# A change to a kernel

A Trainium2 kernel in raw Bass. Each change is traced through the code before it is run; then its result is given, and at the end why.

## The inputs

The reference program's inputs, by name, type and shape:

~~~text
x: float32 [4, 512, 512]
ctx_1024: float32 [4, 512, 256]
L0_xattn_in_proj_w: float32 [512, 256]
L0_xattn_conv_w: float32 [512, 4]
L0_xattn_conv_b: float32 [512]
L0_xattn_x_proj_w: float32 [48, 512]
L0_xattn_dt_proj_w: float32 [512, 16]
L0_xattn_dt_proj_b: float32 [512]
L0_xattn_A_log: float32 [512, 16]
L0_xattn_D: float32 [512]
L0_ffn_wa: float32 [512, 16]
L0_ffn_rg: float32 [16, 512, 256]
L0_ffn_rgb: float32 [16, 256]
L0_ffn_rw1: float32 [16, 512, 256]
L0_ffn_rb1: float32 [16, 256]
L0_ffn_rw2: float32 [16, 256, 512]
L0_ffn_rb2: float32 [16, 512]
L0_ffn_sg: float32 [2, 512, 256]
L0_ffn_sgb: float32 [2, 256]
L0_ffn_sw1: float32 [2, 512, 256]
L0_ffn_sb1: float32 [2, 256]
L0_ffn_sw2: float32 [2, 256, 512]
L0_ffn_sb2: float32 [2, 512]
~~~

## The kernel

This version passes the check below. Parts that the changes do not touch are left out, as marked.

~~~python
from contextlib import ExitStack
import concourse.bass as bass
from concourse import mybir
F32 = mybir.dt.float32
F32R = mybir.dt.float32r
I32 = mybir.dt.int32
U32 = mybir.dt.uint32
ALU = mybir.AluOpType
ACT = mybir.ActivationFunctionType
AX_X = mybir.AxisListType.X
P = 128
BANK = 512
B, L, D = 4, 512, 512
DM, DI, DS, DR, DC = 256, 512, 16, 16, 4
E, SH, F, TOPK = 16, 2, 256, 2
T = B * L
NT = T // P
LT = L // P
EC = DI // P
KC = D // P
MC = DM // P
FC = F // P
STEPS = B * DS
NBLK = (T * TOPK + E * (P - 1)) // P
SLOTS = 4
RING = 4
CROWS = 8
AHEAD = 3
KSPLIT = 2
GROUP = NT // 2
XD = DR + 2 * DS
EPS = 1e-5
def kernel_body(nc, x, ctx_t, in_proj_t, conv_w, conv_b, x_proj_t, dt_proj_t, dt_b,
# ... lines 34 to 37 left out
    with ExitStack() as ctx:
        def sb(name, shape, dt=F32):
            return ctx.enter_context(nc.sbuf_tensor(name, shape, dt))
        def sem(name):
            return ctx.enter_context(nc.semaphore(name))
        ps = ctx.enter_context(nc.psum_tensor("ps", [P, 8, BANK], F32))
        r0 = sb("r0", [P, 10240])
        with ExitStack() as first:
            mem = first.enter_context(nc.sbuf_tensor("mem", [P, 3 * EC * T], F32))
            acc = first.enter_context(nc.sbuf_tensor("acc", [P, NT, DI], F32))
# ... lines 48 to 51 left out
        def view(region, start, *shape):
            n = 1
            for s in shape:
                n *= s
            v = region[:, start:start + n]
            if len(shape) == 2:
                v = v.rearrange("p (a b) -> p a b", b=shape[1])
            if len(shape) == 3:
                v = v.rearrange("p (a b c) -> p a b c", b=shape[1], c=shape[2])
            return v
# ... lines 62 to 72 left out
        PROJ_BANK = (0, 1, 4, 5)
        DT_BANK = (6, 7)
        TURN_BANK = ((0, 1, 4, 5), (0, 1, 4, 5), (0, 1, 4, 5), (6, 7, 4, 5))
        decay = view(r0, 0, 2, EC, L)
        state = view(r0, 4096, 2, EC, L)
        dbu_t = view(ru, 0, 2, LT, DI)
        cb = view(ru, 4096, CROWS, L)
        A_TILES = range(LT - 1)
        Y_BANK = 4
        xb = (view(r0, 8192, LT, D), view(r0, 0, LT, D))
        xn = (view(r0, 6144, LT, D), view(r0, 2048, LT, D))
        gate = view(r0, 4096, EC, L)
        SIDE_BANK = (4, 5, 6, 7)
# ... lines 86 to 91 left out
        sup_head, sup_rest = (v.rearrange("p (s k f) -> p s k f", s=SH, k=KC) for v in (sup_head_all, sup_rest_all))
        sdown_head, sdown_rest = (v.rearrange("p (s c d) -> p s c d", s=SH, c=FC) for v in (sdown_head_all, sdown_rest_all))
        sy_raw = view(rt, UPS + DOWNS, SH * FC, L)
        sy_head, sy_rest = (view(region, UPS + DOWNS, SH * FC, L) for region in (split_d, split_t))
        gates_of = (view(rd, UPS + DOWNS, EC, L), gate, gate, gate)
        GATE_BANK = ((0, 1, 2, 3), SIDE_BANK, SIDE_BANK, SIDE_BANK)
# ... lines 98 to 101 left out
        up_w = view(r0, 0, SLOTS, UP)
        xg = view(r0, 10240 - RING * D, RING, D)
        B1_AT = EC * T - E // 2 * D
        B2_AT = B1_AT + E * 2 * F
# ... lines 106 to 112 stand in the diff
        hg = view(mem, LATE_AT + 4 * D + 4 * F, 2, F)
        hy = view(mem, LATE_AT + 4 * D + 6 * F, 2, F)
        ident = sb("ident", [P, P])
        before = sb("before", [P, P])
# ... lines 117 to 128 left out
        sbg_sb = sb("sbg_sb", [P, SH, FC])
        sb1_sb = sb("sb1_sb", [P, SH, FC])
        sb2_sb = sb("sb2_sb", [P, SH, D])
        stats = sb("stats", [P, 4, 6])
        meanvar = sb("meanvar", [P, 4, 2])
# ... lines 134 to 144 stand in the diff
        topi = sb("topi", [P, NT, 8], U32)
        topf = sb("topf", [P, NT, TOPK])
        cnt_blk = sb("cnt_blk", [P, E])
        wsum = sb("wsum", [P, NT])
        row_i = sb("row_i", [P, P], I32)
        row_f = sb("row_f", [P, P])
        iota_f = sb("iota_f", [P, 48])
        tok_i = sb("tok_i", [P, NT], I32)
        tok_f = sb("tok_f", [P, NT])
        pad_f = sb("pad_f", [P, 1])
        unused = sb("unused", [P, 1])
# ... lines 156 to 158 left out
        slot_blk = sb("slot_blk", [P, TOPK, NT])
        slot_id = sb("slot_id", [P, TOPK, NT])
        row_hot = view(r0, 8192, 2, GROUP, P)
        with ExitStack() as listing:
            blk_val = listing.enter_context(nc.sbuf_tensor("blk_val", [P, 2, GROUP, 2 * NBLK], F32))
# ... lines 164 to 170 stand in the diff
        full = sb("full", [P, E, E])
        nblk = sb("nblk", [P, E])
# ... lines 173 to 175 left out
        picked = sb("picked", [P, TOPK, NT, E])
        y_sb = (sg[:, 0], sg[:, 1], sb2_sb[:, 0], sb2_sb[:, 1])
        scores = (hot[:].rearrange("p k t e -> p (k t e)")[0:E], picked[:].rearrange("p k t e -> p (k t e)")[0:E])
# ... lines 179 to 182 left out
        blk_f = sb("blk_f", [P, NBLK])
        blk_e = sb("blk_e", [P, NBLK], I32)
        blk_new = sb("blk_new", [P, NBLK])
# ... lines 186 to 190 left out
        UPS_SPLIT = KSPLIT * 2 * F
        up_head = view(acc_again, 0, 2, UPS_SPLIT)
# ... lines 193 to 198 stand in the diff
        consts_zeroed consts_made dskip_made nega_made
        proj_ready conv_first conv_tap conv_done u_ready
        xd_ready xd_copied bc_ready bc_copied dt_ready relu_made abs_made exp_made onep_made lost_made
# ... lines 202 to 214 stand in the diff
        hb_ready hg_ready hy_ready hyt_ready hyt_copied o_ready yb_ready y_ready y_even y_odd
        """.split()
        S = {n: sem(n) for n in names}
        def tile(tensor, t):
            return tensor[:, bass.ds(t, 1)].rearrange("p o n -> p (o n)")
        def since(eng, semaphore, count):
            if not (isinstance(count, int) and count <= 0):
# ... lines 222 to 225 left out
        def up_weights(slot_j, first, last):
            return up_w[:, bass.ds(slot_j, 1), first * 2 * F:last * 2 * F].rearrange("p o n -> p (o n)")
# ... lines 228 to 232 left out
        def _(sp):
# ... lines 234 to 282 left out
            def load(weights, r_weights, loaded, j, r):
                e = sp.value_load(blk_e[0:1, ds(j, 1)], min_val=0, max_val=E - 1)
                new = sp.value_load(blk_load[0:1, ds(j, 1)], min_val=0, max_val=1)
                slot_j = sp.value_load(blk_slot[0:1, ds(j, 1)], min_val=0, max_val=SLOTS - 1)
# ... lines 287 to 318 left out
        def _(pool):
# ... lines 320 to 324 left out
            pool.memset(minus_half[:], -0.5).then_inc(s["consts_zeroed"], 1)
            pool.wait_ge(s["consts_zeroed"], 5)
            pool.affine_select(out=ident[:], in_=ident[:], compare_op=ALU.not_equal, fill=1.0, base=0,
                               pattern=[[-1, P]], channel_multiplier=1).then_inc(s["consts_made"], 1)
            pool.affine_select(out=one_pass(before[:]), in_=ones[:], compare_op=ALU.is_gt, fill=0.0, base=0,
                               pattern=[[1, P]], channel_multiplier=-1).then_inc(s["consts_made"], 1)
            pool.tensor_copy(row_f[:], row_i[:]).then_inc(s["consts_made"], 1)
            pool.iota(tok_i[:], [[P, NT]], base=0, channel_multiplier=1).then_inc(s["consts_made"], 1)
            pool.iota(half_i[:], [[16, (NBLK + 3) // 2], [0, 2]], base=-16, channel_multiplier=0).then_inc(s["consts_made"], 1)
            pool.tensor_copy(iota_f[:], row_i[:, 0:48]).then_inc(s["consts_made"], 1)
            pool.wait_ge(s["consts_made"], 6)
            pool.dma_start(xn_dram[T:T + P, :], no_rows).then_inc(s["pad_stored"], 16)
            pool.dma_start(out[T:T + P, :], no_rows).then_inc(s["pad_stored"], 16)
            pool.tensor_copy(tok_f[:], tok_i[:]).then_inc(s["consts_made"], 1)
            pool.tensor_copy(half_f[:], half_i[:]).then_inc(s["consts_made"], 1)
            pool.wait_ge(s["consts_made"], 8)
            pool.tensor_scalar(early_f[:], tok_f[:], float(T), 1.0, ALU.subtract, ALU.mult).then_inc(s["consts_made"], 1)
            pool.tensor_scalar(pad_f[:], tok_f[:, 0:1], float(T), 1.0, ALU.add, ALU.mult).then_inc(s["consts_made"], 1)
            pool.wait_ge(s["loaded_scan"], 16 * 5)
            for b in range(B):
                pool.wait_ge(s["u_ready"], EC * (b + 1))
                for ec in range(EC):
                    pool.tensor_scalar(d_u[:, b, ec], u[:, b, ec], dskip_sb[:, ec:ec + 1], 1.0,
                                       ALU.mult, ALU.mult).then_inc(s["dskip_made"], 1)
            def rstd_first(b):
                pool.wait_ge(s["ln1_var"], b + 1)
# ... lines 351 to 357 stand in the diff
                for ec in range(0, EC, 2):
                    pool.wait_ge(s["state_ready"], EC * k + ec + 2)
                    pool.tensor_tensor(state[:, k % 2, ec:ec + 2], state[:, k % 2, ec:ec + 2], c, ALU.mult).then_inc(
                        s["weighed"], 1)
            def rest(to, value, head, made):
                pool.tensor_tensor(one_pass(to), value, head, ALU.subtract).then_inc(s[made], 1)
            def weight_rests(c):
# ... lines 365 to 367 left out
                    rest(sup_rest_all[:, cols], sup_raw[:, cols], sup_head_all[:, cols], "wr_made")
                else:
# ... lines 370 to 376 stand in the diff
                    pool.wait_ge(s["wah_made"], 1)
                    rest(wa_rest[:], wa_raw[:], wa_head[:], "war_made")
# ... lines 379 to 381 left out
            def rstd_second(b):
                pool.wait_ge(s["ln2_var"], b + 1)
                pool.tensor_tensor(rstd2[:], var_eps2[:], minus_half[:], ALU.pow).then_inc(s["ln2_rstd"], 1)
            def base(b):
                for lt in range(LT):
                    t = b * LT + lt
                    pool.wait_ge(s["xn_ready"], t + 1)
# ... lines 389 to 394 stand in the diff
            rstd_second(1)
            rstd_first(2)
# ... lines 397 to 402 left out
            def store_base(t):
                pool.wait_ge(s["so_added"], t + 1)
                pool.dma_start(out[t * P:(t + 1) * P, :], acc[:, t]).then_inc(s["early_stored" if t < NT // 2 else "late_stored"], 16)
            for t in range(NT - LT):
                store_base(t)
            pool.wait_ge(s["ids_ready"], 1)
# ... lines 409 to 444 left out
        def _(act):
# ... lines 446 to 598 left out
            def hidden_heads(i):
                q = i % (SH * FC)
                act.wait_ge(s["sy_ready"], i + 1)
                act.copy(one_pass(sy_head[:, q]), sy_raw[:, q]).then_inc(s["syh_made"], 1)
# ... lines 603 to 637 left out
            hidden_heads(6)
            gelu(8)
            hidden_heads(7)
# ... lines 641 to 647 left out
            hidden_heads(8)
            hidden_heads(9)
            for i in range(10, 16):
# ... lines 651 to 662 stand in the diff
                since(act, s["h_ready"], j - 1)
                act.copy(one_pass(up_head[:, r % 2]), up_weights(slot_j, 0, KSPLIT)).then_inc(s["uph_made"], 1)
            def hidden_gate(j, half):
                act.wait_ge(s["hb_ready"], j + 1)
                act.activation(hg[:, half], hb[:, half, 0:F], ACT.Gelu).then_inc(s["hg_ready"], 1)
            def turn_hidden(j, half):
                act.wait_ge(s["hyt_ready"], j + 1)
                since(act, s["o_ready"], j - 1)
                act.copy(hyt[:, half], ps[:, 2 + half, 0:F]).then_inc(s["hyt_copied"], 1)
# ... lines 672 to 674 left out
            def step(j, round_, r):
                if not isinstance(j, int) or j + 2 < NBLK:
                    weight_head(j + 2, (r + 2) % RING, round_ + (r + 2) // RING)
                    turn_tokens(j + 2, r % 2)
                hidden_gate(j, r % 2)
                if not isinstance(j, int) or j >= 2:
# ... lines 681 to 692 stand in the diff
                for r in range(RING):
                    step(RING * jj + r, jj, r)
# ... lines 695 to 699 left out
        def _(dve):
            s = S
            for i in range(NT):
                dve.wait_ge(s["conv_first"], i + 1)
                c, ec = conv[:, i % 4], i % EC
                for back in range(1, DC):
                    if back > 1:
                        dve.wait_ge(s["conv_tap"], (DC - 2) * i + back - 1)
                    dve.scalar_tensor_tensor(
                        out=c[:, back:L], in0=ps[:, PROJ_BANK[i % 4], 0:L - back],
                        scalar=convw_sb[:, ec, DC - 1 - back:DC - back], in1=c[:, back:L],
                        op0=ALU.mult, op1=ALU.add).then_inc(s["conv_done" if back == DC - 1 else "conv_tap"], 1)
# ... lines 712 to 742 left out
                dve.tensor_scalar(var_eps[:], meanvar[:, :, 1], EPS, None, ALU.add).then_inc(s["ln1_var"], 1)
# ... lines 744 to 775 left out
            def scans(k):
                half = k % 2
                for ec in range(0, EC, 2):
# ... lines 779 to 781 left out
                    dve.tensor_tensor_scan(state[:, half, ec:ec + 2].rearrange("p e l -> p (e l)"),
                                           decay[:, half, ec:ec + 2].rearrange("p e l -> p (e l)"),
                                           ps[:, ec:ec + 2].rearrange("p e l -> p (e l)"), 0.0, ALU.mult,
                                           ALU.add).then_inc(s["state_ready"], 2)
            def turned_product(k):
# ... lines 787 to 791 left out
                dve.tensor_scalar(dbu_t[:, k % 2, LT - 1], du_t[:, t], bc[:, t, DR + k % DS:DR + k % DS + 1], 1.0,
                                  ALU.mult, ALU.mult, accum_out=unused[:]).then_inc(s["dbut_made_v"], 1)
# ... lines 794 to 797 left out
            for k in range(STEPS):
                if k >= 1:
# ... lines 800 to 813 stand in the diff
                    dve.bn_aggr(meanvar2[:, lt], stats2[:, lt]).then_inc(s["ln2_aggr"], 1)
            def normed(b):
                dve.wait_ge(s["ln2_aggr"], LT * (b + 1))
                dve.tensor_scalar(var_eps2[:], meanvar2[:, :, 1], EPS, None, ALU.add).then_inc(s["ln2_var"], 1)
                dve.wait_ge(s["ln2_rstd"], b + 1)
                if b == 0:
                    dve.wait_ge(s["y_turned"], EC * STEPS)
# ... lines 821 to 824 left out
                for lt in range(LT):
                    dve.tensor_scalar(xn[b % 2][:, lt], acc[:, b * LT + lt], meanvar2[:, lt, 0:1], rstd2[:, lt:lt + 1],
                                      ALU.subtract, ALU.mult).then_inc(s["xn_ready"], 1)
            def token_rests(b):
                for lt in range(LT):
# ... lines 830 to 832 left out
                    dve.tensor_tensor(one_pass(x_rest[b % 2][:, :, cols]), ps[:, SIDE_BANK[lt]].rearrange("p (k n) -> p k n", n=P),
                                      x_head[b % 2][:, :, cols], ALU.subtract).then_inc(s["xr_made"], 1)
            def hidden_rests(i):
                q = i % (SH * FC)
                dve.wait_ge(s["syh_made"], i + 1)
                dve.tensor_tensor(one_pass(sy_rest[:, q]), sy_raw[:, q], sy_head[:, q], ALU.subtract).then_inc(s["syr_made"], 1)
            def hidden_shared(i):
                q = i % (SH * FC)
                dve.wait_ge(s["sg_ready"], i + 1)
                since(dve, s["so_ready"], LT * (i // (SH * FC)))
                dve.scalar_tensor_tensor(out=sy_raw[:, q], in0=ps[:, 2 * (i % 2) + 1],
                                         scalar=sb1_sb[:, q // FC, q % FC:q % FC + 1], in1=sg[:, i % 2],
                                         op0=ALU.add, op1=ALU.mult).then_inc(s["sy_ready"], 1)
            def add_shared(b, tiles):
                for lt in tiles:
                    t = b * LT + lt
                    dve.wait_ge(s["so_ready"], t + 1)
                    dve.wait_ge(s["base_ready"], t + 1)
                    dve.tensor_tensor(acc[:, t], ps[:, 6 + lt % 2], acc[:, t], ALU.add).then_inc(s["so_added"], 1)
            def pick_experts():
                dve.wait_ge(s["consts_made"], 10)
                dve.wait_ge(s["aff_ready"], 1)
                for t in range(NT):
                    dve.max(top[:, t], aff[:, t]).then_inc(s["top_made"], 1)
                dve.wait_ge(s["top_made"], NT)
                for t in range(NT):
                    dve.max_index(topi[:, t], top[:, t], aff[:, t]).then_inc(s["top_made"], 1)
# ... lines 860 to 862 left out
                every_e = iota_f[:, 0:E].unsqueeze(1).to_broadcast([P, NT, E])
                for k in range(TOPK):
                    dve.tensor_tensor(hot[:, k], every_e, topf[:, :, k:k + 1].to_broadcast([P, NT, E]),
                                      ALU.is_equal).then_inc(s["hot_made"], 1)
                dve.wait_ge(s["hot_made"], TOPK)
                dve.tensor_tensor(one_pass(member[:]), hot[:, 0], hot[:, 1], ALU.add).then_inc(s["member_made"], 1)
            def weigh_pairs():
                dve.tensor_tensor(wsum[:], top[:, :, 0], top[:, :, 1], ALU.add).then_inc(s["wsum_made"], 1)
# ... lines 871 to 873 left out
                for k in range(TOPK):
                    dve.tensor_tensor(weight[:, k], top[:, :, k], wsum[:], ALU.mult).then_inc(s["weights_ready"], 1)
            def place_pairs():
# ... lines 877 to 886 left out
                dve.tensor_tensor(slot_base[:], blk_end[:], nblk[:], ALU.subtract).then_inc(s["base_made"], 1)
                dve.wait_ge(s["base_made"], 1)
                dve.wait_ge(s["rank_ready"], 1)
                dve.scalar_tensor_tensor(out=place[:], in0=slot_base[:].unsqueeze(1).to_broadcast([P, NT, E]),
                                         scalar=float(P), in1=ps[:, SIDE_BANK[1], 0:NT * E].rearrange("p (t e) -> p t e", e=E),
                                         op0=ALU.mult, op1=ALU.add).then_inc(s["place_made"], 1)
                dve.wait_ge(s["place_made"], 1)
                for k in range(TOPK):
                    dve.tensor_tensor(picked[:, k], hot[:, k], place[:], ALU.mult).then_inc(s["picked_made"], 1)
                dve.wait_ge(s["picked_made"], TOPK)
                dve.tensor_reduce(slot_f[:], picked[:], AX_X, ALU.add).then_inc(s["slotf_made"], 1)
# ... lines 898 to 902 left out
                dve.tensor_copy(slot_row[:], slot[:]).then_inc(s["slotrow_made"], 1)
                dve.wait_ge(s["slotrow_made"], 1)
                dve.tensor_tensor(slot_blk[:], slot_f[:], slot_row[:], ALU.subtract).then_inc(s["slotrow_made"], 1)
                dve.tensor_tensor(slot_id[:], early_f[:].unsqueeze(1).to_broadcast([P, TOPK, NT]), slot_row[:],
                                  ALU.subtract).then_inc(s["slotrow_made"], 1)
                dve.wait_ge(s["slotrow_made"], 2)
                dve.tensor_scalar(slot_blk[:], slot_blk[:], 1.0 / P, None, ALU.mult).then_inc(s["slotrow_made"], 1)
            def spread_pairs(g):
                k, tiles = g // 2, slice(g % 2 * GROUP, (g % 2 + 1) * GROUP)
                dve.wait_ge(s["slotrow_made"], 4)
                dve.wait_ge(s["weights_ready"], TOPK)
                since(dve, s["group_listed"], g - 1)
                dve.tensor_tensor(row_hot[:, g % 2], row_f[:].unsqueeze(1).to_broadcast([P, GROUP, P]),
                                  slot_row[:, k, tiles].unsqueeze(2).to_broadcast([P, GROUP, P]),
                                  ALU.is_equal).then_inc(s["rowhot_made"], 1)
                since(dve, s["blkval_made"], 2 * g)
                dve.tensor_tensor(blk_hot, iota_f[:, 0:NBLK].unsqueeze(1).to_broadcast([P, GROUP, NBLK]),
                                  slot_blk[:, k, tiles].unsqueeze(2).to_broadcast([P, GROUP, NBLK]),
                                  ALU.is_equal).then_inc(s["blkhot_made"], 1)
                dve.wait_ge(s["blkhot_made"], g + 1)
                for o, value in enumerate((slot_id, weight)):
                    dve.tensor_tensor(blk_val[:, g % 2, :, o * NBLK:(o + 1) * NBLK], blk_hot,
                                      value[:, k, tiles].unsqueeze(2).to_broadcast([P, GROUP, NBLK]),
                                      ALU.mult).then_inc(s["blkval_made"], 1)
            def list_ids():
                dve.wait_ge(s["ids_listed"], 1)
                dve.tensor_scalar(ids[:], ps[:, SIDE_BANK[0], 0:NBLK], pad_f[:, 0:1], None, ALU.add).then_inc(s["ids_ready"], 1)
                dve.tensor_copy(row_w[:], ps[:, SIDE_BANK[0], NBLK:2 * NBLK]).then_inc(s["ids_ready"], 1)
            def list_blocks():
                dve.wait_ge(s["blkval_made"], 2 * 2 * TOPK)
                dve.tensor_tensor(blk_cmp[:], blk_end[:].unsqueeze(1).to_broadcast([P, NBLK, E]),
                                  iota_f[:, 0:NBLK].unsqueeze(2).to_broadcast([P, NBLK, E]), ALU.is_le).then_inc(s["blkc_made"], 1)
                dve.wait_ge(s["blkc_made"], 1)
                dve.tensor_reduce(blk_f[:], blk_cmp[:], AX_X, ALU.add).then_inc(s["blkc_made"], 1)
                dve.wait_ge(s["blkc_made"], 2)
                dve.tensor_scalar(blk_e[:], blk_f[:], float(E - 1), None, ALU.min).then_inc(s["blkc_made"], 1)
                dve.wait_ge(s["blkc_made"], 3)
                dve.memset(blk_new[:, 0:1], 1.0).then_inc(s["new_made"], 1)
# ... lines 941 to 949 stand in the diff
                dve.wait_ge(s["run_made"], 1)
                rounds = (E - 1) // SLOTS
                turn = iota_f[:, SLOTS:SLOTS * rounds + 1:SLOTS]
                dve.tensor_tensor(blk_cmp[:, :, 0:rounds], blk_run[:].unsqueeze(2).to_broadcast([P, NBLK, rounds]),
                                  turn.unsqueeze(1).to_broadcast([P, NBLK, rounds]), ALU.is_ge).then_inc(s["run_made"], 1)
                dve.wait_ge(s["run_made"], 2)
                dve.tensor_reduce(blk_f[:], blk_cmp[:, :, 0:rounds], AX_X, ALU.add).then_inc(s["run_made"], 1)
                dve.wait_ge(s["run_made"], 3)
                dve.scalar_tensor_tensor(out=blk_slot[:], in0=blk_f[:], scalar=-float(SLOTS), in1=blk_run[:],
                                         op0=ALU.mult, op1=ALU.add).then_inc(s["blocks_ready"], 1)
            every, early, late = range(LT), range(LT // 2), range(LT // 2, LT)
            gate_and_add(0, every)
# ... lines 962 to 972 stand in the diff
            hidden_rests(1)
            hidden_shared(3)
# ... lines 975 to 978 left out
            add_shared(0, every)
            gate_and_add(2, early)
            hidden_shared(4)
            gate_and_add(2, late)
            hidden_shared(5)
# ... lines 984 to 1022 left out
            def weight_rest(j, half):
                slot_j = dve.value_load(blk_slot[0:1, ds(j, 1)], min_val=0, max_val=SLOTS - 1)
                dve.wait_ge(s["uph_made"], j + 1)
                dve.tensor_tensor(one_pass(up_rest[:, half]), up_weights(slot_j, 0, KSPLIT), up_head[:, half],
                                  ALU.subtract).then_inc(s["upr_made"], 1)
# ... lines 1028 to 1031 left out
            def hidden_bias(j, half):
# ... lines 1033 to 1036 left out
                dve.tensor_tensor(hb[:, half], ps[:, half], tile(b1_all, e), ALU.add).then_inc(s["hb_ready"], 1)
            def hidden(j, half):
# ... lines 1039 to 1041 left out
                dve.tensor_tensor(hy[:, half], hg[:, half], hb[:, half, F:2 * F], ALU.mult).then_inc(s["hy_ready"], 1)
            def add_bias(j, r, round_):
                e = expert_of(j)
                if not isinstance(j, int) or j >= RING:
                    wait_apart(dve, s["y_odd" if r % 2 else "y_even"], 16 * (RING // 2 * round_ + r // 2 - 1))
                dve.wait_ge(s["o_ready"], j + 1)
                dve.tensor_tensor(y_sb[r], ps[:, 6 + r % 2], tile(b2_all, e), ALU.add).then_inc(s["yb_ready"], 1)
            def step(j, round_, r):
                hidden_bias(j, r % 2)
                if not isinstance(j, int) or 0 < j < NBLK - 1:
                    token_rest(j + 1, (r + 1) % 2)
                if not isinstance(j, int) or j >= 2:
                    add_bias(j - 2, (r - 2) % RING, round_ + (r - 2) // RING)
# ... lines 1055 to 1065 stand in the diff
                if j == 2:
                    dve.wait_ge(s["loaded_b2"], 16 * 2)
# ... lines 1068 to 1076 left out
        def _(pe):
            s = S
            def project_in(b):
                pe.wait_ge(s[f"ctx_{b}"], 16)
                for ec in range(EC):
                    i = b * EC + ec
                    since(pe, s["conv_done"], i - 3)
                    for mc in range(MC):
                        mm = pe.matmul(ps[:, PROJ_BANK[i % 4]], inp_sb[:, mc, ec * P:(ec + 1) * P],
                                       ctx_sb[:, mc, b * L:(b + 1) * L], start=(mc == 0), stop=(mc == MC - 1))
                    mm.then_inc(s["proj_ready"], 1)
            def project_x(b):
                pe.wait_ge(s["u_ready"], EC * (b + 1))
                since(pe, s["xd_copied"], b)
                for ec in range(EC):
                    mm = pe.matmul(ps[0:XD, 2], xproj_sb[:, ec, :], u[:, b, ec],
                                   start=(ec == 0), stop=(ec == EC - 1))
                mm.then_inc(s["xd_ready"], 1)
            def turn_bc(b):
                pe.wait_ge(s["xd_copied"], b + 1)
                since(pe, s["bc_copied"], b)
                for i in range(LT):
                    mm = pe.transpose(ps[:, 3, i * XD:(i + 1) * XD], x_dbl[0:XD, b, i * P:(i + 1) * P], ident[0:XD, 0:XD])
# ... lines 1100 to 1106 left out
            def turn_du(b):
# ... lines 1108 to 1110 left out
                for lt in range(LT):
                    t = b * LT + lt
                    since(pe, s["dut_copied_v" if lt % 2 else "dut_copied_a"], 2 * (b - 1) + lt // 2 + 1)
                    for ec in range(EC):
                        mm = pe.transpose(ps[:, TURN_BANK[b][lt], ec * P:(ec + 1) * P], u[:, b, ec, lt * P:(lt + 1) * P], ident[:])
# ... lines 1116 to 1140 left out
            def products(k, ecs):
                pe.wait_ge(s["dbut_made_v"], k + 1)
                pe.wait_ge(s["dbut_made_a"], len(A_TILES) * (k + 1))
                for ec in ecs:
                    since(pe, s["state_ready"], EC * (k - 1) + ec + 1)
                    for lt in range(LT):
                        mm = pe.transpose(ps[:, ec, lt * P:(lt + 1) * P], dbu_t[:, k % 2, lt, ec * P:(ec + 1) * P], ident[:])
                    mm.then_inc(s["dbu_ready"], 1)
            def seed(b):
# ... lines 1150 to 1153 left out
                for lt in range(LT):
                    since(pe, s["y_drained"], LT * (b - 1) + lt + 1)
                    for ec in range(EC):
                        pe.matmul(ps[:, Y_BANK + lt, ec * P:(ec + 1) * P], d_u[:, b, ec, lt * P:(lt + 1) * P], ident[:],
                                  is_transpose=True, start=(ec == 0), stop=False)
# ... lines 1159 to 1165 stand in the diff
                                       stop=(n == DS - 1 and ec == EC - 1))
                    mm.then_inc(s["y_turned"], 1)
            def turn_gates(b):
                pe.wait_ge(s["gate_ready"], EC * (b + 1))
                since(pe, s["xr_made"], LT * b)
                since(pe, s["logits_copied"], b - 1)
                if b == 2:
                    pe.wait_ge(s["so_added"], LT)
                for lt in range(LT):
                    if b == 0:
                        pe.wait_ge(s["state_ready"], EC * (STEPS - 1) + lt // 2 * 2 + 2)
                    for ec in range(EC):
                        mm = pe.transpose(ps[:, GATE_BANK[b][lt], ec * P:(ec + 1) * P], gates_of[b][:, ec, lt * P:(lt + 1) * P], ident[:])
                    mm.then_inc(s["gt_ready"], 1)
            early, late = range(EC // 2), range(EC // 2, EC)
            pe.wait_ge(s["dut_copied_a"], 2 * (B - 1))
            pe.wait_ge(s["dut_copied_v"], 2 * (B - 1))
# ... lines 1183 to 1196 left out
            def turn_normed(b):
# ... lines 1198 to 1203 left out
                for lt in range(LT):
                    pe.wait_ge(s["xn_ready"], b * LT + lt + 1)
                    for kc in range(KC):
                        mm = pe.transpose(ps[:, SIDE_BANK[lt], kc * P:(kc + 1) * P], xn[b % 2][:, lt, kc * P:(kc + 1) * P], ident[:])
                    mm.then_inc(s["xnt_ready"], 1)
            def split_product(to, operands, first=True, last=True):
                n = len(operands)
                for i, (l_head, l_rest, r_head, r_rest) in enumerate(operands):
                    pe.matmul(to, one_pass(l_head), one_pass(r_head), start=(first and i == 0), stop=False)
                    pe.matmul(to, one_pass(l_head), one_pass(r_rest), start=False, stop=False)
                    mm = pe.matmul(to, one_pass(l_rest), one_pass(r_head), start=False,
# ... lines 1215 to 1231 left out
            def up_shared(i):
                b, q = i // (SH * FC), i % (SH * FC)
                e, fc = q // FC, q % FC
                if i == 0:
                    pe.wait_ge(s["wr_made"], len(SPLIT_AT))
                pe.wait_ge(s["xr_made"], LT * (b + 1))
                since(pe, s["sy_ready"], i - 1)
                for part in range(2):
                    col = part * F + fc * P
                    mm = split_product(ps[:, 2 * (i % 2) + part],
                                       [(sup_head[:, e, kc, col:col + P], sup_rest[:, e, kc, col:col + P],
                                         x_head[b % 2][:, kc], x_rest[b % 2][:, kc]) for kc in range(KC)])
                mm.then_inc(s["sh_ready"], 1)
            def down_shared(b, tiles=range(LT)):
                if b == 0:
                    pe.wait_ge(s["xr_made"], LT * 2)
                if b == 1:
                    pe.wait_ge(s["xr_made"], LT * B)
                for lt in tiles:
                    t = b * LT + lt
                    since(pe, s["so_added"], t - 1)
                    cols = slice(lt * P, (lt + 1) * P)
                    for q in range(SH * FC):
                        pe.wait_ge(s["syr_made"], SH * FC * b + q + 1)
                        mm = split_product(ps[:, 6 + lt % 2],
                                           [(sy_head[:, q, cols], sy_rest[:, q, cols], sdown_head[:, q // FC, q % FC],
                                             sdown_rest[:, q // FC, q % FC])], first=(q == 0), last=(q == SH * FC - 1))
                    mm.then_inc(s["so_ready"], 1)
            def count_and_rank():
                pe.wait_ge(s["member_made"], 1)
                for t in range(NT):
                    mm = pe.matmul(ps[:, SIDE_BANK[0], 0:E], one_pass(ones[:]), one_pass(member[:, t]), start=(t == 0), stop=(t == NT - 1))
                mm.then_inc(s["count_ready"], 1)
                pe.matmul(ps[:, SIDE_BANK[1], 0:NT * E], one_pass(before[:]), one_pass(member[:].rearrange("p t e -> p (t e)")), start=True, stop=False)
                for t in range(NT - 1):
                    mm = pe.matmul(ps[:, SIDE_BANK[1], (t + 1) * E:NT * E], one_pass(ones[:]),
                                   one_pass(member[:, t:t + 1]).to_broadcast([P, NT - 1 - t, E]), start=False, stop=(t == NT - 2))
                mm.then_inc(s["rank_ready"], 1)
            def list_pairs(g):
                pe.wait_ge(s["rowhot_made"], g + 1)
                pe.wait_ge(s["blkval_made"], 2 * (g + 1))
                if g == 0:
                    pe.wait_ge(s["cnt_made"], 1)
                for i in range(GROUP):
                    mm = pe.matmul(ps[:, SIDE_BANK[0], 0:2 * NBLK], row_hot[:, g % 2, i], blk_val[:, g % 2, i],
                                   start=(g == 0 and i == 0), stop=(g == 2 * TOPK - 1 and i == GROUP - 1))
                mm.then_inc(s["ids_listed" if g == 2 * TOPK - 1 else "group_listed"], 1)
# ... lines 1279 to 1286 stand in the diff
            up_shared(3)
            turn_logits(0)
            turn_normed(1)
            down_shared(0)
            turn_gates(2)
            up_shared(4)
            up_shared(5)
            logits(1)
            up_shared(6)
            turn_logits(1)
            turn_normed(2)
            up_shared(7)
            turn_gates(3)
            up_shared(8)
            up_shared(9)
# ... lines 1302 to 1305 left out
            down_shared(1, range(1))
            turn_logits(3)
            down_shared(1, range(1, 3))
# ... lines 1309 to 1316 stand in the diff
            list_pairs(3)
# ... lines 1318 to 1329 stand in the diff
                since(pe, s["xgt_copied"], 2 * (j - 1))
                for kc in range(KC):
                    mm = pe.transpose(ps[:, 4 + r % 2, kc * P:(kc + 1) * P], xg[:, r, kc * P:(kc + 1) * P], ident[:])
                mm.then_inc(s["xgt_ready"], 1)
            def up(j, r):
                slot_j = pe.value_load(blk_slot[0:1, ds(j, 1)], min_val=0, max_val=SLOTS - 1)
                pe.wait_ge(s["xgt_copied"], 2 * (j + 1))
# ... lines 1337 to 1339 left out
                split_product(ps[:, r % 2], [(xgt_head[:, r % 2, kc * P:(kc + 1) * P], xgt_rest[:, r % 2, kc * P:(kc + 1) * P],
                                              up_head[:, r % 2, kc * 2 * F:(kc + 1) * 2 * F],
# ... lines 1342 to 1348 stand in the diff
                pe.wait_ge(s["hy_ready"], j + 1)
                since(pe, s["hyt_copied"], j - 1)
                for fc in range(FC):
                    mm = pe.transpose(ps[:, 2 + r % 2, fc * P:(fc + 1) * P], hy[:, r % 2, fc * P:(fc + 1) * P], ident[:])
                mm.then_inc(s["hyt_ready"], 1)
            def down(j, r, round_):
# ... lines 1355 to 1360 stand in the diff
                                   start=(fc == 0), stop=(fc == FC - 1))
                mm.then_inc(s["o_ready"], 1)
            def step(j, round_, r):
                up(j + 1, (r + 1) % RING)
                turn_hidden(j, r)
                if not isinstance(j, int) or j + 3 < NBLK:
# ... lines 1367 to 1374 stand in the diff
                step(j, 0, j)
            with pe.Fori(1, (NBLK - 2) // RING) as jj:
# ... lines 1377 to 1380 left out
            last = NBLK - 1
            up(last, last % RING)
            turn_hidden(last - 1, (last - 1) % RING)
            down(last - 2, (last - 2) % RING, (last - 2) // RING)
            turn_hidden(last, last % RING)
            down(last - 1, (last - 1) % RING, (last - 1) // RING)
            down(last, last % RING, last // RING)
# ... lines 1388 to 1430 left out
~~~

## The check

Each version is built for the chip and then run in the instruction-level simulator with its race detector on. The run must end, and the outputs must be finite and agree with the reference within bounds. A version can fail by a data race, a semaphore race, a deadlock, NaN or inf, wrong values, a read of memory that it has not written, or a refusal by the build. The simulator fills memory that was never written with NaN and refuses most reads of bytes that still belong to an earlier tile.

## Change 1, to the kernel above

~~~diff
--- before.py
+++ after.py
@@ -106,7 +106,6 @@
         LATE_AT = B2_AT + E * D
         down_w = view(mem, 0, SLOTS, FC * D).rearrange("p s (c d) -> p s c d", c=FC)
         b2_all = view(mem, B2_AT, E, D)
-        xgt = view(mem, LATE_AT, 2, D)
         hyt = view(mem, LATE_AT + 4 * D, 2, F)
         b1_all = view(mem, B1_AT, E, 2 * F)
         hb = view(mem, LATE_AT + 2 * D, 2, 2 * F)
@@ -134,11 +133,11 @@
         rstd = sb("rstd", [P, 4])
         shift = sb("shift", [P, 4])
         var_eps = sb("var_eps", [P, 4])
+        var_eps2 = sb("var_eps2", [P, 4])
+        minus_half = sb("minus_half", [P, 4])
         stats2 = sb("stats2", [P, 4, 6])
         meanvar2 = sb("meanvar2", [P, 4, 2])
-        var_eps2 = sb("var_eps2", [P, 4])
         rstd2 = sb("rstd2", [P, 4])
-        minus_half = sb("minus_half", [P, 4])
         sg = sb("sg", [P, 2, L])
         aff = sb("aff", [P, NT, E])
         top = sb("top", [P, NT, 8])
@@ -164,7 +163,6 @@
         blk_val_again = sb("blk_val_again", [P, 2 * GROUP * 2 * NBLK])
         half_i = sb("half_i", [P, 2 * ((NBLK + 3) // 2)], I32)
         half_f = sb("half_f", [P, 2 * ((NBLK + 3) // 2)])
-        blk_bar = sb("blk_bar", [P, NBLK])
         blk_wait = sb("blk_wait", [P, NBLK], I32)
         hot = sb("hot", [P, TOPK, NT, E])
         member = sb("member", [P, NT, E])
@@ -193,6 +191,7 @@
         up_rest = view(acc_again, 2 * UPS_SPLIT, 2, UPS_SPLIT)
         xgt_head = view(blk_val_again, 0, 2, KSPLIT * P)
         xgt_rest = view(blk_val_again, 2 * KSPLIT * P, 2, KSPLIT * P)
+        xgt = picked[:].rearrange("p k t e -> p (k t e)").rearrange("p (h d) -> p h d", h=2)
         names = """
         waits_passed loaded_first loaded_scan loaded_b1 loaded_b2 loaded_shared loaded_sup loaded_sdown
         ctx_0 ctx_1 ctx_2 ctx_3
@@ -202,13 +201,13 @@
         ln_made relu_less delta_ready du_made dut_ready dut_copied_a dut_copied_v
         decay_zeroed decay_ready dbut_made_v dbut_made_a dbu_ready state_ready weighed y_turned y_drained
         cm_stored cb_0 cb_1 cb_2 cb_3 cb_4 cb_5 cb_6 cb_7
-        x_even x_odd ln1_stat ln1_aggr ln1_var ln1_rstd ln1_ready gate_ready gt_ready gated x1_ready
+        x_even x_odd ln1_stat ln1_aggr ln1_var ln1_rstd ln1_ready gate_ready gt_ready gated x1_ready weighed_last
         ln2_stat ln2_aggr ln2_var ln2_rstd xn_ready xnt_ready xnt_copied base_xn base_ready logits_ready
         xn_even_stored xn_odd_stored b2s_made
         aff_ready top_made topf_made hot_made member_made rank_ready count_ready
         cnt_made nblk_made base_made place_made picked_made slotf_made slots_ready
         wsum_made weights_ready
-        blkc_made new_made bar_made run_made blocks_ready slotrow_made rowhot_made blkhot_made blkval_made group_listed ids_listed ids_ready
+        blkc_made new_made  run_made blocks_ready slotrow_made rowhot_made blkhot_made blkval_made group_listed ids_listed ids_ready
         early_stored late_stored pad_stored
         sh_ready sg_ready sy_ready syh_made syr_made wh_made wr_made wah_made war_made xr_made scores_ready scores_copied logits_copied so_ready so_added
         uph_made upr_made xgr_made up_0 up_1 up_2 up_3 down_0 down_1 down_2 down_3 xg_0 xg_1 xg_2 xg_3 xgt_ready xgt_copied h_ready
@@ -351,7 +350,6 @@
                 since(pool, s["gate_ready"], EC * b)
                 pool.tensor_tensor(rstd[:], var_eps[:], minus_half[:], ALU.pow).then_inc(s["ln1_rstd"], 1)
             rstd_first(0)
-            pool.wait_ge(s["bc_copied"], B)
             def weigh(k):
                 pool.wait_ge(s[f"cb_{k % CROWS}"], 16 * (k // CROWS + 1))
                 c = cb[:, k % CROWS].unsqueeze(1).to_broadcast([P, 2, L])
@@ -370,7 +368,8 @@
                     cols = slice((c - 4) * HALF, (c - 3) * HALF)
                     rest(sdown_rest_all[:, cols], sdown_raw[:, cols], sdown_head_all[:, cols], "wr_made")
             for k in range(STEPS):
-                weigh(k)
+                if k + 1 < STEPS:
+                    weigh(k)
                 if k == 2 * DS:
                     pool.wait_ge(s["loaded_shared"], 16 * 4)
                     pool.tensor_tensor(sb2_sb[:, 0], sb2_sb[:, 0], sb2_sb[:, 1], ALU.add).then_inc(s["b2s_made"], 1)
@@ -389,6 +388,9 @@
                     pool.tensor_tensor(acc[:, t], acc[:, t], xn[b % 2][:, lt], ALU.add).then_inc(s["base_xn"], 1)
                     pool.wait_ge(s["base_xn"], t + 1)
                     pool.tensor_tensor(acc[:, t], acc[:, t], sb2_sb[:, 0], ALU.add).then_inc(s["base_ready"], 1)
+            for lt in range(LT):
+                pool.wait_ge(s["gated"], lt + 1)
+                pool.tensor_tensor(acc[:, lt], acc[:, lt], xb[0][:, lt], ALU.add).then_inc(s["x1_ready"], 1)
             rstd_second(0)
             rstd_first(1)
             base(0)
@@ -651,12 +653,11 @@
                 gelu(i)
                 if i > 10:
                     hidden_heads(i - 1)
-            hidden_heads(15)
             def turn_tokens(j, half):
                 act.wait_ge(s["xgt_ready"], j + 1)
                 since(act, s["h_ready"], j - 1)
                 act.copy(one_pass(xgt_head[:, half]), ps[:, 4 + half, 0:KSPLIT * P]).then_inc(s["xgt_copied"], 1)
-                act.copy(xgt[:, half, KSPLIT * P:D], ps[:, 4 + half, KSPLIT * P:D]).then_inc(s["xgt_copied"], 1)
+                act.copy(xgt[:, half], ps[:, 4 + half, KSPLIT * P:D]).then_inc(s["xgt_copied"], 1)
             def weight_head(j, r, round_):
                 slot_j = act.value_load(blk_slot[0:1, ds(j, 1)], min_val=0, max_val=SLOTS - 1)
                 act.wait_ge(s[f"up_{r}"], 16 * (round_ + 1))
@@ -681,12 +682,12 @@
                     block_result(j - 2, (r - 2) % RING)
                 turn_hidden(j, r % 2)
             act.wait_ge(s["blocks_ready"], 3)
+            turn_tokens(0, 0)
+            hidden_heads(15)
+            turn_tokens(1, 1)
             act.wait_ge(s["early_stored"], 16 * NT // 2)
             weight_head(0, 0, 0)
             weight_head(1, 1, 0)
-            act.wait_ge(s["so_ready"], NT)
-            turn_tokens(0, 0)
-            turn_tokens(1, 1)
             for j in range(RING):
                 step(j, 0, j)
             with act.Fori(1, (NBLK - 2) // RING) as jj:
@@ -800,14 +801,26 @@
                     scans(k)
                 if k + 2 < STEPS:
                     turned_product(k + 2)
+            last = STEPS - 1
+            dve.wait_ge(s[f"cb_{last % CROWS}"], 16 * (last // CROWS + 1))
+            for ec in range(0, EC, 2):
+                dve.wait_ge(s["state_ready"], EC * last + ec + 2)
+                dve.tensor_tensor(state[:, last % 2, ec:ec + 2], state[:, last % 2, ec:ec + 2],
+                                  cb[:, last % CROWS].unsqueeze(1).to_broadcast([P, 2, L]), ALU.mult).then_inc(s["weighed_last"], 1)
+            def gate_tile(t, b, lt):
+                dve.wait_ge(s["y_drained"], t + 1)
+                dve.wait_ge(s["gt_ready"], t + 1)
+                dve.tensor_tensor(acc[:, t], ps[:, GATE_BANK[b][lt]], acc[:, t], ALU.mult).then_inc(s["gated"], 1)
             def gate_and_add(b, tiles):
+                if b == 0:
+                    for lt in tiles:
+                        gate_tile(lt, 0, lt)
                 for lt in tiles:
                     t = b * LT + lt
-                    dve.wait_ge(s["y_drained"], t + 1)
-                    dve.wait_ge(s["gt_ready"], t + 1)
-                    dve.tensor_tensor(acc[:, t], ps[:, GATE_BANK[b][lt]], acc[:, t], ALU.mult).then_inc(s["gated"], 1)
-                    dve.wait_ge(s["gated"], t + 1)
-                    dve.tensor_tensor(acc[:, t], acc[:, t], xb[b % 2][:, lt], ALU.add).then_inc(s["x1_ready"], 1)
+                    if b > 0:
+                        gate_tile(t, b, lt)
+                        dve.wait_ge(s["gated"], t + 1)
+                        dve.tensor_tensor(acc[:, t], acc[:, t], xb[b % 2][:, lt], ALU.add).then_inc(s["x1_ready"], 1)
                     dve.wait_ge(s["x1_ready"], t + 1)
                     dve.bn_stats(stats2[:, lt], acc[:, t]).then_inc(s["ln2_stat"], 1)
                     dve.wait_ge(s["ln2_stat"], t + 1)
@@ -941,10 +954,7 @@
                 dve.tensor_tensor(blk_new[:, 1:NBLK], blk_e[:, 1:NBLK], blk_e[:, 0:NBLK - 1], ALU.not_equal).then_inc(s["new_made"], 1)
                 dve.wait_ge(s["new_made"], 2)
                 dve.tensor_copy(blk_load[:], blk_new[:]).then_inc(s["blocks_ready"], 1)
-                dve.scalar_tensor_tensor(out=blk_bar[:], in0=blk_f[:], scalar=float(E) - 0.5, in1=blk_new[:],
-                                         op0=ALU.is_gt, op1=ALU.max).then_inc(s["bar_made"], 1)
-                dve.wait_ge(s["bar_made"], 1)
-                dve.scalar_tensor_tensor(out=blk_wait[:], in0=blk_bar[:], scalar=16.0, in1=half_f[:, 1:NBLK + 1],
+                dve.scalar_tensor_tensor(out=blk_wait[:], in0=blk_new[:], scalar=16.0, in1=half_f[:, 1:NBLK + 1],
                                          op0=ALU.mult, op1=ALU.add).then_inc(s["blocks_ready"], 1)
                 dve.tensor_tensor_scan(blk_run[:], ones[:, 0:NBLK], blk_new[:], -1.0, ALU.mult, ALU.add).then_inc(s["run_made"], 1)
                 dve.wait_ge(s["run_made"], 1)
@@ -962,11 +972,11 @@
             normed(0)
             token_rests(0)
             first_norm(1)
+            hidden_shared(0)
             gate_and_add(1, early)
-            hidden_shared(0)
-            gate_and_add(1, late)
             hidden_shared(1)
             hidden_rests(0)
+            gate_and_add(1, late)
             normed(1)
             first_norm(2)
             hidden_shared(2)
@@ -1055,11 +1065,13 @@
                 hidden(j, r % 2)
                 if not isinstance(j, int) or j + 2 < NBLK:
                     weight_rest(j + 2, r % 2)
-            weight_rest(0, 0)
-            weight_rest(1, 1)
-            add_shared(3, every)
             token_rest(0, 0)
             token_rest(1, 1)
+            add_shared(3, range(1))
+            weight_rest(0, 0)
+            add_shared(3, range(1, 2))
+            weight_rest(1, 1)
+            add_shared(3, range(2, LT))
             for j in range(2 * RING):
                 if j == 0:
                     dve.wait_ge(s["loaded_b1"], 16 * 2)
@@ -1159,7 +1171,10 @@
             def sum_states(k, ecs):
                 n = k % DS
                 for ec in ecs:
-                    pe.wait_ge(s["weighed"], 2 * k + ec // 2 + 1)
+                    if k + 1 < STEPS:
+                        pe.wait_ge(s["weighed"], 2 * k + ec // 2 + 1)
+                    else:
+                        pe.wait_ge(s["weighed_last"], ec // 2 + 1)
                     for lt in range(LT):
                         mm = pe.matmul(ps[:, Y_BANK + lt, ec * P:(ec + 1) * P], state[:, k % 2, ec, lt * P:(lt + 1) * P],
                                        ident[:], is_transpose=True, start=False,
@@ -1279,8 +1294,8 @@
             pe.wait_ge(s["loaded_shared"], 16 * 4)
             turn_normed(0)
             up_shared(0)
+            up_shared(1)
             turn_gates(1)
-            up_shared(1)
             up_shared(2)
             pe.wait_ge(s["war_made"], 1)
             logits(0)
@@ -1309,8 +1324,8 @@
             count_and_rank()
             down_shared(1, range(3, LT))
             up_shared(10)
+            up_shared(11)
             list_pairs(0)
-            up_shared(11)
             list_pairs(1)
             up_shared(12)
             list_pairs(2)
@@ -1318,12 +1333,6 @@
             down_shared(2)
             up_shared(13)
             up_shared(14)
-            up_shared(15)
-            down_shared(3)
-            pe.wait_ge(s["blocks_ready"], 3)
-            pe.wait_ge(s["sy_ready"], SH * FC * B)
-            pe.wait_ge(s["ids_ready"], 2)
-            pe.wait_ge(s["so_added"], NT)
             def turn_tokens(j, r, round_):
                 pe.wait_ge(s[f"xg_{r}"], 16 * (round_ + 1))
                 since(pe, s["xgr_made"], j - 1)
@@ -1342,7 +1351,7 @@
                                               up_rest[:, r % 2, kc * 2 * F:(kc + 1) * 2 * F])
                                              for kc in range(KSPLIT)], last=False)
                 for kc in range(KSPLIT, KC):
-                    mm = pe.matmul(ps[:, r % 2], xgt[:, r % 2, kc * P:(kc + 1) * P], up_weights(slot_j, kc, kc + 1),
+                    mm = pe.matmul(ps[:, r % 2], xgt[:, r % 2, (kc - KSPLIT) * P:(kc - KSPLIT + 1) * P], up_weights(slot_j, kc, kc + 1),
                                    start=False, stop=(kc == KC - 1))
                 mm.then_inc(s["h_ready"], 1)
             def turn_hidden(j, r):
@@ -1355,6 +1364,8 @@
                 slot_j = pe.value_load(blk_slot[0:1, ds(j, 1)], min_val=0, max_val=SLOTS - 1)
                 pe.wait_ge(s["hyt_copied"], j + 1)
                 pe.wait_ge(s[f"down_{r}"], 16 * (round_ + 1))
+                if isinstance(j, int) and j == 0:
+                    pe.wait_ge(s["so_added"], NT)
                 since(pe, s["yb_ready"], j - 1)
                 for fc in range(FC):
                     mm = pe.matmul(ps[:, 6 + r % 2], hyt[:, r % 2, fc * P:(fc + 1) * P], down_weights(slot_j, fc),
@@ -1367,8 +1378,13 @@
                     turn_tokens(j + 3, (r + 3) % RING, round_ + (r + 3) // RING)
                 if not isinstance(j, int) or j >= 1:
                     down(j - 1, (r - 1) % RING, round_ + (r - 1) // RING)
+            up_shared(15)
+            pe.wait_ge(s["blocks_ready"], 3)
+            pe.wait_ge(s["ids_ready"], 2)
             turn_tokens(0, 0, 0)
             turn_tokens(1, 1, 0)
+            down_shared(3)
+            pe.wait_ge(s["sy_ready"], SH * FC * B)
             up(0, 0)
             turn_tokens(2, 2, 0)
             for j in range(RING):
~~~

### Trace

1. Hunks in order.
- `xgt` leaves `mem`. It becomes a view of `picked`, [P,2,256], and the ACT copy and PE index match that.
- `var_eps2` and `minus_half` move in declaration order.
- `blk_bar` and `bar_made` go. `blk_wait` now uses `blk_new`.
- `weighed_last` is new. Pool stops at k=62, and DVE weighs k=63.
- Pool loses `bc_copied`.
- Pool adds `xb[0]` for batch 0. DVE gates that batch's four tiles first.
- ACT: `hidden_heads(15)` moves after `turn_tokens(0, 0)`, and the `so_ready` wait goes.
- DVE: `hidden_shared(0)` moves ahead of `gate_and_add(1, early)`, and `token_rest` moves before a split `add_shared(3)`.
- PE: `up_shared(1)` and `up_shared(11)` move up. Banks 4/5 token transposes precede `down_shared(3)`. `so_added` NT moves to `down(0)`.

2. Does the new `xgt` fit, and is `picked` free? `picked` holds 2·16·16 = 512 fp32 per partition, viewed as h=2, d=256. The ACT source `KSPLIT * P:D` is 256 wide, and PE uses (kc-2)·128 for kc 2 and 3, giving 0 and 128. The last placement read is the `slot_f` reduce. ACT writes only after `blocks_ready` 3, later in DVE's dependent chain. Its `scores` alias belongs to the router logits, consumed before `pick_experts`. The alias closes.

3. Is the final weighing ordered? STEPS=64, last=63, and the cb wait is 16·(7+1)=128 on `cb_7`. DVE waits `state_ready` 4·63+2=254, then 256, and increments `weighed_last` to 1, then 2. PE waits ec//2+1, giving 1,1,2,2. Pool's total falls to 126, and PE's last wait on it is 2·62+1+1=126. Counts agree. The removed `bc_copied` wait guarded no Pool read of `bc`: `weigh` reads cb after its DMA semaphore and state after `state_ready`.

4. Is Pool's batch-0 addition ordered? DVE increments `gated` to 1..4. Pool waits lt+1, then writes `acc[:, lt]` and increments `x1_ready`. DVE waits `x1_ready` t+1 before `bn_stats`. DVE's own increments start at t=4, after it waited for 4, so the two incrementing engines are separated. The move of `rstd_second(0)` behind four additions needs only `gated`, which DVE issues before waiting for Pool. It holds. Both SBUF inputs are legal for Pool.

5. Early PSUM reuse: banks 4 and 5 held the listing and rank results. `ids_ready` 2 follows both DVE reads of bank 4, and the bank 5 read in `place_pairs` precedes `blocks_ready` through the chain. `down_shared(3)` uses banks 6/7, disjoint from the transposes. `up(0, 0)` writes bank 0 after `sy_ready` 16, so the last shared hidden read is over. `down(0)` writes bank 6 after `so_added` 16. No collision is visible.

6. Can the moved waits form a cycle? PE `turn_tokens(0)` waits for `xg_0`. Pool's printed stores before `ids_ready` need `so_added` only up to 12, supplied by `down_shared(2)`. `hidden_heads(15)` now follows ACT's `blocks_ready` 3, so DVE must reach `list_blocks` before `hidden_rests(15)`. That order is left out, as is the spread order around `up_shared(11)`, so neither supports a finding. After that, `token_rest(1)` precedes `add_shared(3, range(1))`, while PE issues both transposes before `down_shared(3)`. With three pieces of `add_shared(3)`, `so_added` runs 13, 14, 16, and PE needs only t-1. `weight_rest(0)` and `weight_rest(1)` need ACT heads gated by `early_stored`. `up_head` and `up_rest` occupy 0..4095, acc tiles 0..7, exactly the early ones.

7. Swaps at the start: `up_shared(1)` writes banks 2/3 and waits `sy_ready` 0. `turn_gates(1)` writes 4..7. `up_shared(2)` needs `sy_ready` 1, now supplied earlier. These close.

8. What did `blk_bar` contribute? Its value was max(blk_f > 15.5, blk_new). `blk_f` counts experts whose end is at or before the block. NBLK = (4096+2032)//128 = 47. Blocks beyond the last used one have `blk_f` = 16, while `blk_e` is clamped to 15. For them `blk_new` is 0 if expert 15 had a block or a trailing block came before, but the old bar was 1.

9. What does the number order? `half_f[:, 1:]` is -16, 0, 0, 16, 16, .... With flag 1, block 0 gets 0, block 1 gets 16, block 2 gets 16, block 3 gets 32. That is 16 times the number of earlier opposite-parity blocks, up to and including j-1. With flag 0, block 3 gets 16, so block 2 is excused. For j=45 the values are 368 with the flag and 352 without; for j=46 likewise 368 and 352. This matches an even/odd output DMA pair (`y_even`, `y_odd`), though the scatter and the consumer of `blk_wait` are in omitted lines.

10. Is excusing j-1 harmless in trailing blocks? In one expert the tokens are distinct, so two real blocks do not touch one row. Unfilled places do: `ids` is the listed sum plus `pad_f`, and `pad_f` is T+p. A trailing block has no listed pair, so row p of every trailing block names `out[T + p]`. The final, partly filled block of expert 15 also names some of those rows. Thus blocks 45 and 46 address the same 128 DRAM rows whenever both trail.

11. Do trailing blocks occur? Used blocks are the sum of ceil(count/128). Filling all 47 needs nearly every expert to have a wasteful remainder. With counts near 256, about 40 are used, leaving several trailing blocks. Their flag drops from 1 to 0. The Trainium skill on DMA says that accumulating DMAs touching the same bytes must be separated by the earlier one's completion semaphore, as nothing holds the bytes between read and write. The ring waits in `add_bias` reach only the same parity, j-4, and do not order j-1.

12. Weighing: buffers, final weighing, Pool addition and PSUM reuse all close, with two omitted queue orders as residual deadlock risk. The fault supported by the arithmetic is the lost barrier for trailing blocks: adjacent output accumulations onto `out[T:T+P]` lose their order. Real rows should stay right, and the race detector would speak before any value check. The forecast is a DRAM data race, tempered by the omitted scatter lines.

Verdict before the run: it fails with a data race (chance of passing: 22 in 100).

### Result

The version failed with a data race.

~~~text
RaceCondition: Single-core race (core 0)
READ(out) without proper synchronization with prior op WRITE(out) that updates y_even to 320, but this READ only waited on y_even >= 304. Both are SDMA packets (numbered per (queue, engine) ring, over the whole run, in the order their producers registered them): prior is packet #103 on SWDGE queue 0 (qPoolDynamic) engine 9; current is packet #104 on SWDGE queue 0 (qPoolDynamic) engine 9: same ring (engine 9), but no packet from #103 up to (not including) #104 carries DMB, and a bit on the later packet itself orders nothing before it. Remedy: DMB on the earlier packet (or one between them) if t [cut]
Prior Instruction I-2616 :  PL DMACopy out=[dt.float32@out_set:[[512, 2176], [1, 512]]] in=[dt.float32@sb2_sb_set:[[1024, 128], [1, 512]], dt.uint32@ids_set+38:[[47, 128], [1, 1]], R[Pool_last_index_2614]] queue=qPoolDynamic mode=Copy oob_is_err=True cce_op=AluOpType.add single_packet=False ant_dge_precooked=False  update:S[y_even]+=16
Current Instruction I-2632 :  PL DMACopy out=[dt.float32@out_set:[[512, 2176], [1, 512]]] in=[dt.float32@sb2_sb_set+512:[[1024, 128], [1, 512]], dt.uint32@ids_set+39:[[47, 128], [1, 1]], R[Pool_last_index_2630]] queue=qPoolDynamic mode=Copy oob_is_err=True cce_op=AluOpType.add single_packet=False ant_dge_precooked=False  update:S[y_odd]+=16
~~~

## Trying a fix

Steps 8 to 11 found it. The current DMA is block 39: flag 0 gives `half_f[:, 40]` = 304, while block 38's `y_even` update ends at 320. `blk_bar` is needed again; `new_made` can count its write. The message's remedy is cut.

~~~diff
--- before.py
+++ after.py
@@ -164,4 +164,5 @@
         half_i = sb("half_i", [P, 2 * ((NBLK + 3) // 2)], I32)
         half_f = sb("half_f", [P, 2 * ((NBLK + 3) // 2)])
+        blk_bar = sb("blk_bar", [P, NBLK])
         blk_wait = sb("blk_wait", [P, NBLK], I32)
         hot = sb("hot", [P, TOPK, NT, E])
@@ -955,5 +956,8 @@
                 dve.wait_ge(s["new_made"], 2)
                 dve.tensor_copy(blk_load[:], blk_new[:]).then_inc(s["blocks_ready"], 1)
-                dve.scalar_tensor_tensor(out=blk_wait[:], in0=blk_new[:], scalar=16.0, in1=half_f[:, 1:NBLK + 1],
+                dve.scalar_tensor_tensor(out=blk_bar[:], in0=blk_f[:], scalar=float(E) - 0.5, in1=blk_new[:],
+                                         op0=ALU.is_gt, op1=ALU.max).then_inc(s["new_made"], 1)
+                dve.wait_ge(s["new_made"], 3)
+                dve.scalar_tensor_tensor(out=blk_wait[:], in0=blk_bar[:], scalar=16.0, in1=half_f[:, 1:NBLK + 1],
                                          op0=ALU.mult, op1=ALU.add).then_inc(s["blocks_ready"], 1)
                 dve.tensor_tensor_scan(blk_run[:], ones[:, 0:NBLK], blk_new[:], -1.0, ALU.mult, ALU.add).then_inc(s["run_made"], 1)
~~~

Trailing blocks have `blk_f` 16, so their flag is 1 and block 39 waits for 320. `blk_new` stays unchanged for the scan. The third `new_made` increment follows the wait for 2. `blk_bar` takes 188 bytes per partition, which the kernel before the change also held. The failing run had already reached block 39, so the moved waits passed their start; a value error or a late fault remains possible. Chance of passing: 90 in 100.

The patched version passed the check.

The run passed, so the restored flag orders the adjacent scatters, and no later fault or deadlock shows in the simulator; the patched version was not run on a chip. It cures the fault. It gives up the removal of `blk_bar` and the overlap of trailing scatters; `bar_made` stays gone. Writing the flag into `blk_f`, which is later overwritten, might also serve; no run tested that or the reorderings alone.

## Why change 1 failed

The rule is on the Trainium skill's DMA page: an accumulating DMA reads its destination and writes it later, so another access to the same bytes needs a wait on the earlier one's semaphore. Before the change the `is_gt` test on `blk_f` supplied that wait, and the clamp in `blk_e` could not hide it.

On a chip the two accumulates are equally unordered and an addition can be lost. By the printed ids only rows from T on are shared, and whether those count is not printed (not run).

The trace in hindsight. The forecast was right. Step 8 decided it by asking what `blk_bar` supplied; steps 9 and 10 hold and gave the waits and the shared rows. Step 10 took blocks 45 and 46 as its example, while the run reported an earlier pair; its remark about expert 15's partly filled block covers that pair if block 38 was expert 15's last, which is not printed. Step 11's "about 40 are used" was an estimate, and its scatter was in left-out lines, as is the wait that uses `blk_wait`, on which the patch rests; the message confirms an accumulating DMA onto `out` with indices from `ids`. The queue-order doubts of step 6 rested on left-out lines; the patched version keeps those reorderings and ends, so they did not deadlock in this check.

To carry over. When a flag that lengthens a wait between an accumulating DMA and another access of the same bytes is simplified, evaluate it for every block that runs, padding blocks included: a clamped expert number can hide their boundary while their indices still name the same spare rows.
